# A change to a kernel

A Trainium2 kernel in raw Bass. Each change is traced through the code before it is run; then its result is given, and at the end why.

## The reference

~~~python
import numpy as np
import jax
import jax.numpy as jnp
def _softmax(x, axis=-1):
    return jax.nn.softmax(x, axis=axis)
def _gelu(x):
    return jax.nn.gelu(x, approximate=True)
def _silu(x):
    return jax.nn.silu(x)
def _sigmoid(x):
    return jax.nn.sigmoid(x)
def _layernorm(x, axis=-1, eps=1e-05):
    m = jnp.mean(x, axis=axis, keepdims=True)
    v = jnp.var(x, axis=axis, keepdims=True)
    return (x - m) / jnp.sqrt(v + eps)
def _scatter_add(tgt, idx, src, axis=0):
    return tgt.at[idx].add(src)
def _segment_sum(src, seg, n):
    return jax.ops.segment_sum(src, seg, n)
kernel_name = 'mk_prb_d1_jaxref_r8_2a11e2'
def setup_inputs(seed: int=0):
    np.random.seed(seed)
    _w = jnp.asarray
    def _L0_attn_setup():
        import jax, jax.numpy as jnp
        import numpy as np
        NUM_HEADS = 16
        def _rope_tables(seq_len, head_dim, dtype):
            pos = jnp.arange(seq_len, dtype=jnp.float32)
            inv = jnp.power(10000.0, -2.0 * jnp.arange(head_dim // 2, dtype=jnp.float32) / head_dim)
            ang = pos[:, None] * inv[None, :]
            cos = jnp.repeat(jnp.cos(ang), 2, axis=-1).astype(dtype)
            sin = jnp.repeat(jnp.sin(ang), 2, axis=-1).astype(dtype)
            return (cos[None, None], sin[None, None])
        def _rotate_half_interleaved(x):
            x2 = jnp.stack([-x[..., 1::2], x[..., ::2]], axis=-1)
            return x2.reshape(x.shape)
        key = jax.random.key(seed)
        k0, k1, k2, k3 = jax.random.split(key, 4)
        B, N, C = (2, 256, 128)
        s = 1.0 / np.sqrt(C)
        return {'x': jax.random.normal(k0, (B, N, C), dtype=jnp.float32), 'Wq': jax.random.normal(k1, (C, C), dtype=jnp.float32) * s, 'Wk': jax.random.normal(k2, (C, C), dtype=jnp.float32) * s, 'Wv': jax.random.normal(k3, (C, C), dtype=jnp.float32) * s}
    _L0_attn_in = _L0_attn_setup()
    def _L0_ffn_setup():
        import jax, jax.numpy as jnp
        import numpy as np
        B, S, E, H, NE, TOP_K = (4, 256, 128, 256, 8, 2)
        key = jax.random.key(seed)
        ks = jax.random.split(key, 5)
        s = 0.02
        return {'x': jax.random.normal(ks[0], (B, S, E), jnp.float32), 'w1': jax.random.normal(ks[1], (NE, E, H), jnp.float32) * s, 'b1': jnp.zeros((NE, H), jnp.float32), 'w2': jax.random.normal(ks[2], (NE, H, H), jnp.float32) * s, 'b2': jnp.zeros((NE, H), jnp.float32), 'w3': jax.random.normal(ks[3], (NE, H, E), jnp.float32) * s, 'b3': jnp.zeros((NE, E), jnp.float32), 'gate_w': jax.random.normal(ks[4], (E, NE), jnp.float32) * s, 'gate_b': jnp.zeros((NE,), jnp.float32)}
    _L0_ffn_in = _L0_ffn_setup()
    _d = {'L0_attn_x': _L0_attn_in['x'], 'L0_attn_Wq': _L0_attn_in['Wq'], 'L0_attn_Wk': _L0_attn_in['Wk'], 'L0_attn_Wv': _L0_attn_in['Wv'], 'L0_ffn_w1': _L0_ffn_in['w1'], 'L0_ffn_b1': _L0_ffn_in['b1'], 'L0_ffn_w2': _L0_ffn_in['w2'], 'L0_ffn_b2': _L0_ffn_in['b2'], 'L0_ffn_w3': _L0_ffn_in['w3'], 'L0_ffn_b3': _L0_ffn_in['b3'], 'L0_ffn_gate_w': _L0_ffn_in['gate_w'], 'L0_ffn_gate_b': _L0_ffn_in['gate_b']}
    _x0 = _d['L0_attn_x']
    _d['L0_attn_x'] = jax.random.normal(jax.random.fold_in(jax.random.key(seed), 1), (4, 1024, 128), dtype=_x0.dtype)
    del _x0
    return _d
def reference(L0_attn_x, L0_attn_Wq, L0_attn_Wk, L0_attn_Wv, L0_ffn_w1, L0_ffn_b1, L0_ffn_w2, L0_ffn_b2, L0_ffn_w3, L0_ffn_b3, L0_ffn_gate_w, L0_ffn_gate_b):
    def _L0_attn_ref(x, Wq, Wk, Wv):
        import jax, jax.numpy as jnp
        import numpy as np
        NUM_HEADS = 16
        def _rope_tables(seq_len, head_dim, dtype):
            pos = jnp.arange(seq_len, dtype=jnp.float32)
            inv = jnp.power(10000.0, -2.0 * jnp.arange(head_dim // 2, dtype=jnp.float32) / head_dim)
            ang = pos[:, None] * inv[None, :]
            cos = jnp.repeat(jnp.cos(ang), 2, axis=-1).astype(dtype)
            sin = jnp.repeat(jnp.sin(ang), 2, axis=-1).astype(dtype)
            return (cos[None, None], sin[None, None])
        def _rotate_half_interleaved(x):
            x2 = jnp.stack([-x[..., 1::2], x[..., ::2]], axis=-1)
            return x2.reshape(x.shape)
        B, N, C = x.shape
        H = NUM_HEADS
        D = C // H
        scale = D ** (-0.5)
        def heads(y):
            return y.reshape(B, N, H, D).transpose(0, 2, 1, 3)
        q = heads(x @ Wq.T)
        k = heads(x @ Wk.T)
        v = heads(x @ Wv.T)
        cos, sin = _rope_tables(N, D, x.dtype)
        q = q * cos + _rotate_half_interleaved(q) * sin
        k = k * cos + _rotate_half_interleaved(k) * sin
        attn = jnp.einsum('bhnd,bhmd->bhnm', q, k) * scale
        attn = jax.nn.softmax(attn, axis=-1)
        out = jnp.einsum('bhnm,bhmd->bhnd', attn, v)
        return out.transpose(0, 2, 1, 3).reshape(B, N, C)
    def _L0_ffn_ref(x, w1, b1, w2, b2, w3, b3, gate_w, gate_b):
        import jax, jax.numpy as jnp
        import numpy as np
        B, S, E, H, NE, TOP_K = (4, 256, 128, 256, 8, 2)
        gate_weights = jax.nn.softmax(x @ gate_w + gate_b, axis=-1)
        topk_vals, topk_idx = jax.lax.top_k(gate_weights, TOP_K)
        h = jax.nn.gelu(jnp.einsum('bse,neh->bsnh', x, w1) + b1, approximate=False)
        h = jax.nn.gelu(jnp.einsum('bsnh,nhk->bsnk', h, w2) + b2, approximate=False)
        expert_out = jnp.einsum('bsnh,nhe->bsne', h, w3) + b3
        gathered = jnp.take_along_axis(expert_out, topk_idx[..., None], axis=2)
        return jnp.sum(topk_vals[..., None] * gathered, axis=2)
    x = L0_attn_x
    xn = _layernorm(x, axis=-1)
    x = x + _L0_attn_ref(xn, L0_attn_Wq, L0_attn_Wk, L0_attn_Wv) + _L0_ffn_ref(xn, L0_ffn_w1, L0_ffn_b1, L0_ffn_w2, L0_ffn_b2, L0_ffn_w3, L0_ffn_b3, L0_ffn_gate_w, L0_ffn_gate_b)
    return x
_drawn_inputs = setup_inputs
def setup_inputs(seed=0):
    import zlib
    import numpy as np
    out = dict(_drawn_inputs(seed))
    spreads = {'L0_ffn_b1': (0.0, 0.8),
     'L0_ffn_b2': (0.0, 0.8),
     'L0_ffn_b3': (0.0, 0.333),
     'L0_ffn_gate_b': (0.0, 0.47)}
    factors = {'L0_ffn_w1': 8.0, 'L0_ffn_w2': 8.0, 'L0_ffn_w3': 8.0, 'L0_ffn_gate_w': 2.893}
    for name, (base, spread) in spreads.items():
        noise = np.random.default_rng([zlib.crc32(name.encode()), seed]).standard_normal(out[name].shape)
        drawn = base * np.exp(spread * noise) if base else spread * noise
        out[name] = jnp.asarray(drawn.astype(out[name].dtype))
    for name, factor in factors.items():
        out[name] = (out[name] * factor).astype(out[name].dtype)
    return out
~~~

## The kernel

This version passes the check below. Parts that the changes do not touch are left out, as marked.

~~~python
import concourse.bass as bass
from concourse import mybir
from contextlib import ExitStack
F32 = mybir.dt.float32
F32R = mybir.dt.float32r
I32 = mybir.dt.int32
U32 = mybir.dt.uint32
ACT = mybir.ActivationFunctionType
ALU = mybir.AluOpType
AX = mybir.AxisListType
P = 128
B, N, C = 4, 1024, 128
# ... lines 13 to 16 left out
TILES = B * N // P
BT = N // P
HALF = N // 2
MT = N // P
# ... lines 21 to 29 stand in the diff
GROUPS = 2 * HALF_GROUPS
KEYS_READ = HALF_GROUPS + (MT * HG // 2 - 1) // 3 + 1
# ... lines 32 to 36 left out
GATHER = 5
SAFE_SCORE = 60.0
# ... lines 39 to 50 stand in the diff
def block_ending_in(g):
    for mt, h in heads_of(g):
# ... lines 53 to 65 left out
def plan_jobs():
# ... lines 67 to 84 left out
        for part in range(2):
# ... lines 86 to 88 left out
    jobs.update((divmod(n, BLOCKS), job) for n, job in turns.items())
    return jobs, {divmod(n, BLOCKS): g for n, g in joins.items()}
# ... lines 91 to 97 stand in the diff
STAGED = (11, 13)
def aux_of_turn(t, half):
# ... lines 100 to 102 left out
def build(nc, x, Wq, Wk, Wv, w1, b1, w2, b2, w3, b3, gw, gb, rope_cos, rope_sin, consts, out):
    ctx = ExitStack()
    with ctx:
        def sb(name, shape, dt=F32):
            return ctx.enter_context(nc.sbuf_tensor(name, shape, dt))
        def sem(name):
            return ctx.enter_context(nc.semaphore(name))
# ... lines 110 to 117 stand in the diff
        attn_all = sb("attn_all", [P, STEPS, BT, HG * D])
        cst = sb("cst", [P, CST])
        ident, before, ones = cst[:, 0:P], cst[:, P:2 * P], cst[:, 2 * P:3 * P]
        prefer = cst[:, 384:392]
# ... lines 122 to 127 stand in the diff
        probs = sb("probs", [P, PROB_RING, HG, HALF])
        o_sb = sb("o_sb", [P, HALF])
# ... lines 130 to 133 left out
        expert_i = sb("expert_i", [P, 40], I32)
# ... lines 135 to 137 left out
        zeros = sb("zeros", [P, HALF // 2])
# ... lines 139 to 148 left out
        mean = sb("mean", [P, TILES])
        std = sb("std", [P, 4, TILES])
# ... lines 151 to 157 stand in the diff
        def square_of(g):
            if g % 4 < 2:
# ... lines 160 to 164 left out
        def part(lo, size):
            return work[:, lo:lo + size]
# ... lines 167 to 169 left out
        w_st = part(0, 2 * WCOLS).rearrange("p (a n) -> p a n", a=2)
        w1_sb = w_st[:, :, 0:HID]
# ... lines 172 to 178 stand in the diff
        b3_sb = part(6144, E_ * C).rearrange("p (e c) -> p e c", e=E_)
        b3_st = part(7168, 2 * C).rearrange("p (a c) -> p a c", a=2)
        b12_st = part(7424, 8).rearrange("p (a l h) -> p a l h", a=2, l=2)
# ... lines 182 to 195 left out
        y_ps = [bank(6), bank(7)]
        h1_ps, h2_ps = [bank(2), bank(3)], [bank(4), bank(5)]
        names = """x_loaded0 x_loaded0b x_loaded1 x_loaded2 x_loaded3 small_loaded gate_loaded rope_loaded0 rope_loaded1 bias_loaded
# ... lines 199 to 214 stand in the diff
        def _(sp):
            xv = x.rearrange("b (k p) c -> p b k c", p=P)
            for k in range(2):
                sp.dma_start(x_all[:, 4 * k:4 * k + 4, :], xv[:, 0, 4 * k:4 * k + 4]).then_inc(S[("x_loaded0", "x_loaded0b")[k]], 16)
            for m in range(2):
# ... lines 220 to 222 left out
                if m == 0:
# ... lines 224 to 226 left out
                    sp.dma_start(wvg[:, C:VG], gw).then_inc(S["gate_loaded"], 16)
# ... lines 228 to 231 left out
            def wait_parts(g):
                u = g % 2
                sp.wait_ge(hi_made[u], g // 2 + 1)
                sp.wait_ge(again_made[u], g // 2 + 1)
                sp.wait_ge(lo_made[u], g // 2 + 1)
            def store_parts(g):
                b, m, u = g // 4, g // 2 % 2, g % 2
                wait_parts(g)
                sp.dma_start((k_d, q_d)[u][b * G * P:(b + 1) * G * P, m * HALF:(m + 1) * HALF],
                             parts[:, g % 4].bitcast(F32)).then_inc(parts_stored[g % 4], 16)
# ... lines 242 to 246 left out
            def load_half(dst, src, t, half, signal):
                cols = slice(half * HALF, (half + 1) * HALF)
                sp.dma_start(dst[:, cols].bitcast(F32), src[bass.ds(t * P, P), cols]).then_inc(signal, 16)
# ... lines 250 to 258 left out
            def load_expert(e):
                sp.dma_start(w_all[:, e, 0:HID], w1[e]).then_inc(S["w_loaded"], 16)
                sp.dma_start(w_all[:, e, HID:3 * HID].rearrange("p (k n) -> p k n", k=2),
# ... lines 262 to 274 stand in the diff
                sp.wait_ge(rot_made[u], g // 2)
                sp.wait_ge(hi_made[u], g // 2)
                for odd in range(2):
                    sp.dma_start(t_sin[odd:P:2, u, :], rot[1 - odd:P:2, u, :]).then_inc(exchanged[u], 16)
            def stored_before(t, *slots):
                if t == 1 or t % G == 0:
                    for k in slots:
                        sp.wait_ge(parts_stored[k], 16 * (t // G + 1))
            for t in range(SPLIT):
                for j in range(BLOCKS):
# ... lines 285 to 292 left out
                        load_half(q_st, q_d, t + 1, 0, S["q0_loaded"])
                    if j == 3 * BLOCKS // 4:
# ... lines 295 to 304 stand in the diff
                        store_parts(g)
                    job = JOBS.get((t, j), ("none",))
                    if job[0] == "plain" and job[2]:
                        exchange_rows(job[1])
                    if t * BLOCKS + j == EXPERT_LOADS[0]:
                        for u in range(2):
                            sp.wait_ge(hi_made[u], 2 * B)
                            sp.wait_ge(sq_made[u], 2 * B)
                        sp.dma_start(b3_sb.rearrange("p e c -> p (e c)"),
                                     b3.rearrange("(a e) c -> a (e c)", a=1).partition_broadcast(P)).then_inc(S["bias_loaded"], 16)
                        for k in range(4):
                            sp.wait_ge(parts_stored[k], 16 * B)
                    if t * BLOCKS + j in EXPERT_LOADS:
                        sp.wait_ge(S["scores_done"], group_units(t) + j * GROUPS // BLOCKS)
                        load_expert(EXPERT_LOADS.index(t * BLOCKS + j))
# ... lines 320 to 333 stand in the diff
                sp.wait_ge(S["scores_done"], group_units(t) + KEYS_READ)
# ... lines 335 to 342 left out
            with sp.If(sp.value_load(flag_i[0:1, 0:1], min_val=0, max_val=1)):
# ... lines 344 to 348 left out
                sp.wait_ge(S["out_stored"], 16 * (B + 1))
# ... lines 350 to 352 left out
                sp.wait_ge(S["fb_stored"], 16 * B)
            sp.wait_ge(S["out_stored"], 16 * (B + 1))
        @block.gpsimd
        def _(pool):
# ... lines 357 to 389 left out
            nc.gpsimd.tensor_copy(high(3), rot[:, 1, :]).then_inc(hi_made[1], 1)
# ... lines 391 to 393 left out
            def block_done(n):
                pool.wait_ge(S["pv_done"], BLOCKS + n)
            def scatter(i):
                for c in range(2):
                    nc.gpsimd.indirect_dma_start(
                        out=slots_x_d, out_offset=bass.IndirectOffsetOnAxis(ap=slot_i[:, c, i:i + 1].bitcast(U32), axis=0),
                        in_=xn_all[:, i, :], in_offset=None).then_inc(S["x_scattered"], 16)
            starts = plan_scatter()
            assert max(starts) <= (SPLIT - 1) * BLOCKS + MT + 2
            for t in range(SPLIT):
                for j in range(BLOCKS):
# ... lines 405 to 422 stand in the diff
                if i >= 1:
# ... lines 424 to 432 left out
        def _(act):
            for k, w in enumerate((Wq, Wk, Wv)):
                act.dma_start(w_raw[:, k * C:(k + 1) * C], w).then_inc(S["small_loaded"], 16)
            act.dma_start(cst[:], consts).then_inc(S["small_loaded"], 16)
            act.wait_ge(S["stats_made"], 1)
            nc.scalar.activation(std[:, 0, 0:BT], std[:, 1, 0:BT], ACT.Sqrt).then_inc(S["std_made"], 1)
            act.wait_ge(S["zero_made"], 1)
            nc.scalar.activation(fb[:, 3:4], zeros[:, 0:1], ACT.Exp)
            act.wait_ge(S["wT_made"], 1)
            for k in range(2):
                src = o_ps[:, k * C:(k + 1) * C]
# ... lines 444 to 472 left out
            def attention_exps(t):
                for u in range(UNITS):
                    j, pair = divmod(u, 2)
# ... lines 476 to 483 left out
            def group_exps(t, phase, first=False):
                for g in range(GROUPS):
                    if isinstance(t, int) and (t, g) == ROUTE_EXP:
                        act.wait_ge(S["max_made"], 1)
                        nc.scalar.activation(rt[:, 1], rt[:, 0], ACT.Exp).then_inc(S["exp_made"], 1)
                    act.wait_ge(S["scores_done"], group_units(t) + (g + 1))
                    if g >= GROUP_RING:
                        act.wait_ge(S["pv_done"], t * BLOCKS + (BLOCKS + blocks_full(g - GROUP_RING)))
                    elif first:
                        act.wait_ge(S["pv_done"], t * BLOCKS + BLOCKS)
                    elif isinstance(t, int) and t == GROUPED:
                        act.wait_ge(S["pv_done"], t * BLOCKS + (BLOCKS - PROB_RING + (3 * g + 2) // HG + 1))
                    else:
                        act.wait_ge(S["pv_done"], t * BLOCKS + blocks_full(g - GROUP_RING + GROUPS))
# ... lines 498 to 500 left out
                                         ACT.Exp, scale=SCALE).then_inc(S["exp_done"], 1)
# ... lines 502 to 517 stand in the diff
                group_exps(i * 2, 0)
                group_exps(i * 2 + 1, 1)
            act.wait_ge(S["flag_made"], 1)
            with act.If(act.value_load(flag_i[0:1, 0:1], min_val=0, max_val=1)):
                with act.Fori(0, STEPS) as t:
                    for n in range(HG * MT):
                        act.wait_ge(S["fb_shift"], t * (HG * MT) + (n + 1))
                        nc.scalar.activation(probs[:, 0, 0:2, :].rearrange("p h n -> p (h n)"), score_ps[0], ACT.Exp,
                                             scale=SCALE, bias=fb[:, 1:2]).then_inc(S["fb_exp"], 1)
        @block.vector
        def _(dve):
            dve.sem_inc(S["y_made"], 2)
            links = {}
            def link(ins, chain="dve_chain"):
                links[chain] = links.get(chain, 0) + 1
                ins.then_inc(S[chain], 1)
                dve.wait_ge(S[chain], links[chain])
# ... lines 535 to 647 left out
            def join_parts(g, stage):
# ... lines 649 to 655 left out
                elif stage == 1:
                    dve.wait_ge(hi_made[u], g // 2 + 1)
                    nc.vector.tensor_tensor(low(g), rot[:, u, :], high(g).bitcast(F32), ALU.subtract).then_inc(lo_made[u], 1)
                    nc.vector.tensor_copy(high(g, 1), high(g)).then_inc(again_made[u], 1)
                else:
                    dve.wait_ge(S["aux_done"], AUX[("norm", g // 4 - 1)] + 1)
                    nc.vector.tensor_tensor(square_of(g), rot[:, u, :], rot[:, u, :], ALU.mult).then_inc(sq_made[u], 1)
            def copy_o(t, half):
                dve.wait_ge(S["pv_done"], t * BLOCKS + (BLOCKS + (half + 1) * MT))
                nc.vector.tensor_copy(o_sb[:], o_ps).then_inc(S["o_copied"], 1)
            def normalise(t, half):
# ... lines 667 to 670 left out
                nc.vector.tensor_tensor(attn_all[:, bass.ds(t, 1), 4 * half:4 * half + 4, :].rearrange("p a k (h d) -> p (a k h) d", d=D),
                                        o[:, :, 0:D], o_rec[:].rearrange("p (a b) -> p a b", b=1).to_broadcast([P, 4 * HG, D]),
                                        ALU.mult).then_inc(S["aux_read"], 1)
# ... lines 674 to 676 left out
            def route(n):
                prefer_b = prefer.rearrange("p (a e) -> p a e", a=1).to_broadcast([P, TILES, E_])
# ... lines 679 to 685 stand in the diff
                    nc.vector.tensor_tensor(rt[:, 0], logits[:], per_tile(rs[:, 0]), ALU.subtract).then_inc(S["max_made"], 1)
                elif n == 1:
                    dve.wait_ge(S["exp_made"], 1)
# ... lines 689 to 708 left out
                elif n == 8:
                    nc.vector.tensor_tensor(rt[:, 8], rt[:, 4], rt[:, 5], ALU.add).then_inc(S["masks_made"], 1)
# ... lines 711 to 717 left out
                elif n == 10:
                    for e in range(E_ // 2, E_):
                        ins = nc.vector.tensor_tensor_scan(rt[:, 10, :, e], rt[:, 7, :, e], rt[:, 9, :, e], 0.0, ALU.mult, ALU.add)
# ... lines 721 to 748 stand in the diff
                dve.wait_ge(S["aux_done"], n + 1)
                nc.vector.tensor_copy(rt[:, 11], aux_ps[:, 0:TILES * E_].rearrange("p (k e) -> p k e", e=E_))
                nc.vector.tensor_copy(rt[:, 9], aux_ps[:, TILES * E_:2 * TILES * E_].rearrange("p (k e) -> p k e", e=E_))\
                    .then_inc(S["aux_read"], 1)
            def make_flag():
# ... lines 754 to 759 left out
                link(nc.vector.tensor_reduce(bound_row[:, 0:1], tops[:, :, 0:16], AX.XY, ALU.max))
                link(nc.vector.tensor_scalar(bound_row[:, 1:2], bound_row[:, 0:1], (SAFE_SCORE / SCALE) ** 2, None, ALU.is_le))
# ... lines 762 to 773 stand in the diff
                if not first:
                    dve.wait_ge(S["g2_done"], j - 1)
                nc.vector.tensor_copy(b12_st[:, par], b12[:, :, bass.ds(e, 1), :].rearrange("p l a h -> p l (a h)"))
                nc.vector.tensor_copy(w_st[:, par, 0:3 * HID], w_all[:, bass.ds(e, 1), 0:3 * HID].rearrange("p a n -> p (a n)"))\
                    .then_inc(S["wa_made"], 1)
            def stage_back(j, par, e, first=False):
                if not first:
                    dve.wait_ge(S["l3_done"], j - 1)
                    dve.wait_ge(S["y_made"], j + 1)
# ... lines 783 to 795 stand in the diff
                        copy_o(t - 1, 1)
# ... lines 797 to 826 left out
                    if t == SPLIT - 1 and j in STAGED:
                        n = STAGED.index(j)
                        dve.wait_ge(S["w_loaded"], 16 * 3 * E_)
                        dve.wait_ge(S["bias_loaded"], 16)
                        e = expert_of(n)
                        stage_front(n, n, e, True)
# ... lines 833 to 858 stand in the diff
                else:
# ... lines 860 to 868 left out
            def finish_rows(tile, tiles):
                b, k = tile // BT, tile % BT
                def rows(a):
# ... lines 872 to 916 left out
        def _(pe):
# ... lines 918 to 1019 left out
            def turn(t, half):
                free_aux(aux_of_turn(t, half))
                pe.wait_ge(S["o_copied"], t * 2 + (half + 1))
# ... lines 1023 to 1046 stand in the diff
                ins.then_inc(S["l3_done"], 1)
            def extra_piece(t, j):
# ... lines 1049 to 1064 left out
            def group_scores(t, g, first=False):
                half = g // HALF_GROUPS
                pairs = heads_of(g)
# ... lines 1068 to 1123 left out
            for t in range(GROUPED):
                for j in range(BLOCKS):
# ... lines 1126 to 1135 left out
                    values(t, j, first=(t == 0 and j == 0))
# ... lines 1137 to 1154 stand in the diff
                step(i * 2 + 1, 1)
            step(STEPS - 2, 0)
# ... lines 1157 to 1185 left out
def _constants():
    import numpy as np
    d = np.arange(C) % D
    inv = np.power(np.float32(10000.0), (np.float32(-2.0) * np.arange(D // 2, dtype=np.float32) / np.float32(D)).astype(np.float32))
    ang = (np.arange(N, dtype=np.float32)[:, None] * inv.astype(np.float32)[None, :]).astype(np.float32)
# ... lines 1191 to 1203 stand in the diff
    import numpy as _np
    import concourse.bacc as _bacc
# ... lines 1206 to 1220 left out
~~~

## The check

Each version is built for the chip and then run in the instruction-level simulator with its race detector on. The run must end, and the outputs must be finite and agree with the reference within bounds. A version can fail by a data race, a semaphore race, a deadlock, NaN or inf, wrong values, a read of memory that it has not written, or a refusal by the build. The simulator fills memory that was never written with NaN and refuses most reads of bytes that still belong to an earlier tile.

## Change 1, to the kernel above

~~~diff
--- before.py
+++ after.py
@@ -21,9 +21,15 @@
 SCALE = float(D) ** -0.5
 EPS = 1e-5
 E_, HID = 8, 256
-ST = 256
-SLOT_TILES = (2 * B * N + E_ * (ST - 1)) // ST
-SLOT_ROOM = SLOT_TILES + 1
+UNIT = 128
+ST = 2 * UNIT
+UNIT_ROOM = (2 * B * N + E_ * (UNIT - 1)) // UNIT
+PAIRS = 2 * B * N // ST
+SINGLES = UNIT_ROOM - 2 * PAIRS
+SLOT_TILES = PAIRS + SINGLES
+CYCLE = 12
+CYCLES = (SLOT_TILES - 3) // CYCLE
+ZERO_PIECES = -(-UNIT_ROOM // 16)
 UNITS = 2 * MT * 2
 BLOCKS = 2 * MT
 HALF_GROUPS = -(-MT * HG // 3)
@@ -39,12 +45,18 @@
 ROWS = 4 * D
 WCOLS = 4 * HID
 VG = C + E_
-CST = 3 * P + 8 + 40 + 32 + 32
+CST = 3 * P + 8 + 40 + 32 + 32 + 40
 RSQRT_GUESS = 0x5F3759DF
 WARM = 10
 WARM_AGAIN = 4
 WARM_LATE = (3, 1)
 FIRST_SCATTER = 66
+def slot_tile(i, n):
+    singles = (n + 6) // 6
+    if n % 6 == 5:
+        return i * CYCLE + (n + 2), 1, i * 2 + (2 * PAIRS + singles)
+    return i * CYCLE + (n + 2), 2, i * (CYCLE - 2) * 2 + (n + 2 - singles) * 2
+TILE_ORDER = [slot_tile(i, n) for i in range(CYCLES) for n in range(-2 if i == 0 else 0, CYCLE)] + [slot_tile(CYCLES, 0)]
 def heads_of(g):
     r = g % HALF_GROUPS
     return [divmod(n, HG) for n in range(3 * r, min(3 * r + 3, MT * HG))]
@@ -91,7 +103,7 @@
 JOBS, JOINS = plan_jobs()
 AUX = {job: n for n, job in enumerate([JOBS[p] for p in sorted(JOBS)] + [("turn", SPLIT - 1, 1)])}
 ROUTE_EXP = (2, 7)
-ROUTE = {divmod(block, BLOCKS): n for n, block in enumerate((35, 40, 41, 43, 47, 49, 51, 52, 53, 54, 55, 56, 58, 60, 61, 62, 63, 65, 66))}
+ROUTE = {divmod(block, BLOCKS): n for n, block in enumerate((35, 40, 41, 43, 47, 49, 51, 52, 53, 54, 55, 56, 57, 58, 59, 60, 61, 62, 63, 65, 66))}
 def plan_scatter():
     return {FIRST_SCATTER + 9 * i // 4: i for i in range(TILES)}
 EXPERT_LOADS = tuple(BLOCKS * (SPLIT - 2) + n for n in (13, 14, 17, 18, 19, 20, 21, 22))
@@ -110,8 +122,8 @@
         def dram(name, shape, dt=F32):
             return nc.dram_tensor(name, shape, dt, kind="Internal").ap()
         q_d, k_d = dram("q_d", (STEPS * P, N)), dram("k_d", (STEPS * P, N))
-        slots_x_d = dram("slots_x_d", (SLOT_ROOM * ST, C))
-        slots_y_d = dram("slots_y_d", (SLOT_TILES * ST, C))
+        slots_x_d = dram("slots_x_d", (ZERO_PIECES * 16 * UNIT, C))
+        slots_y_d = dram("slots_y_d", (UNIT_ROOM * UNIT, C))
         x_all = sb("x_all", [P, TILES, C])
         xn_all = sb("xn_all", [P, TILES, C])
         v_all = sb("v_all", [P, STEPS, MT, HG * D])
@@ -122,6 +134,7 @@
         iota_tile = cst[:, 392:432]
         iota_fill = cst[:, 432:464]
         head_of = cst[:, 464:496]
+        odd_tile = cst[:, 496:536]
         k_st = sb("k_st", [P, N], F32R)
         q_st = sb("q_st", [P, N], F32R)
         v_st = sb("v_st", [P, MT, HG, 32])
@@ -151,7 +164,7 @@
         rt = sb("rt", [P, 12, TILES, E_])
         rs = sb("rs", [P, 8, TILES])
         rcmp = sb("rcmp", [P, 40, E_])
-        r8 = sb("r8", [P, 4, E_])
+        r8 = sb("r8", [P, 12, E_])
         fb = sb("fb", [P, 4])
         def high(g, copy=0):
             return parts[:, g % 4, (0, (1, 2)[g % 2])[copy], :]
@@ -172,7 +185,7 @@
         w2_sb = w_st[:, :, HID:3 * HID].rearrange("p a (k n) -> p a k n", k=2)
         w3_sb = w_st[:, :, 3 * HID:WCOLS].rearrange("p a (k n) -> p a k n", k=2)
         w_all = parts[:].bitcast(F32).rearrange("p g s n -> p (g s n)").rearrange("p (e n) -> p e n", e=E_)
-        xs_sb = part(2048, 1024).rearrange("p (a k n) -> p a k n", a=2, k=2)
+        xs_sb = part(2048, 1024).rearrange("p (q n) -> p q n", q=4)
         xsT = part(3072, 512).rearrange("p (a n) -> p a n", a=2)
         h1, h2 = (part(lo, 1024).rearrange("p (a k n) -> p a k n", a=2, k=2) for lo in (3584, 4608))
         y_sb = part(5632, 512).rearrange("p (a k c) -> p a k c", a=2, k=2)
@@ -199,16 +212,16 @@
             wT_made wT_copied stats_made std_made rows_made batch_rows_made trans_done xnT0_made proj_done proj_read
             rot_made0 rot_made1 hi_made0 hi_made1 again_made0 again_made1 lo_made0 lo_made1 sq_made0 sq_made1 parts_stored0 parts_stored1 parts_stored2 parts_stored3
             exchanged0 exchanged1 parts_cleared k00_loaded v0_done v0_copied v0_read aux_done aux_read dve_chain dve_pro_chain
-            max_made exp_made masks_made routed zero_made x_zeroed x_scattered
+            max_made exp_made masks_made experts_made routed zero_made x_zeroed x_scattered
             st_init ka_loaded kb_loaded q0_loaded q1_loaded v_loaded scores_done exp_done pv_done
             o_copied norm_chain flag_made
-            w_loaded wa_made wb_made xs_in0 xs_in1 xsT_made
+            w_loaded wa_made wb_made xs_in0 xs_in1 xs_in2 xs_in3 xsT_made
             l1_done l2_done l3_done g1_done g2_done y_made y_stored0 y_stored1
             gathered combined comb_chain out_ready out_stored
             fb_loaded fb_v_loaded fb_scores fb_max fb_shift fb_exp fb_turned fb_copied fb_pv fb_chain fb_normed fb_ready fb_stored""".split()
         S = {n: sem(n) for n in names}
         parts_stored, rot_made, hi_made, again_made, lo_made, sq_made, y_stored, xs_in, rope_loaded, exchanged = (
-            [S[f"{n}{k}"] for k in range(4 if n == "parts_stored" else 2)] for n in ("parts_stored", "rot_made", "hi_made", "again_made", "lo_made", "sq_made", "y_stored",
+            [S[f"{n}{k}"] for k in range(4 if n in ("parts_stored", "xs_in") else 2)] for n in ("parts_stored", "rot_made", "hi_made", "again_made", "lo_made", "sq_made", "y_stored",
                                                        "xs_in", "rope_loaded", "exchanged"))
         block = ctx.enter_context(nc.Block())
         @block.sync
@@ -262,13 +275,15 @@
                              w2[e].rearrange("(k p) n -> p k n", p=P)).then_inc(S["w_loaded"], 16)
                 sp.dma_start(w_all[:, e, 3 * HID:WCOLS].rearrange("p (k n) -> p k n", k=2),
                              w3[e].rearrange("(k p) n -> p k n", p=P)).then_inc(S["w_loaded"], 16)
-            def load_rows(pair, par, first=False):
+            def load_rows(i, n, first=False):
+                j, units, unit = slot_tile(i, n)
+                q = (n + 2) % 4
                 if not first:
-                    sp.wait_ge(S["xsT_made"], pair * 2 - 2)
+                    sp.wait_ge(S["xsT_made"], j - 3)
                 for c in range(4):
-                    sp.dma_start(xs_sb[32 * c:32 * c + 32, par].rearrange("r k (t c) -> r (k t) c", c=32),
-                                 slots_x_d[bass.ds(pair * (2 * ST), 2 * ST), 32 * c:32 * c + 32].rearrange("(t r) c -> r t c", r=32))\
-                        .then_inc(xs_in[par], 16)
+                    sp.dma_start(xs_sb[32 * c:32 * c + 32, q, 0:units * UNIT].rearrange("r (t c) -> r t c", c=32),
+                                 slots_x_d[bass.ds(unit * UNIT, units * UNIT), 32 * c:32 * c + 32].rearrange("(t r) c -> r t c", r=32))\
+                        .then_inc(xs_in[q], 16)
             def exchange_rows(g):
                 u = g % 2
                 sp.wait_ge(S["aux_read"], AUX[("plain", g, 1)] + 1)
@@ -295,10 +310,10 @@
                         stored_before(t + 1, 0)
                         sp.wait_ge(S["scores_done"], group_units(t) + (KEYS_READ if t >= GROUPED else 3 * UNITS // 4))
                         load_half(k_st, k_d, t + 1, 0, S["ka_loaded"])
-                    if t == 1 and 2 <= j < 2 + SLOT_ROOM // 8:
+                    if t == 1 and 2 <= j < 2 + ZERO_PIECES:
                         r = j - 2
                         sp.wait_ge(S["scores_done"], t * UNITS + 2 * j)
-                        sp.dma_start(slots_x_d[r * 8 * ST:(r + 1) * 8 * ST, :].rearrange("(p a j) c -> p a (j c)", p=P, a=4),
+                        sp.dma_start(slots_x_d[r * 16 * UNIT:(r + 1) * 16 * UNIT, :].rearrange("(p a j) c -> p a (j c)", p=P, a=4),
                                      parts[:, :, 3, :].bitcast(F32)).then_inc(S["x_zeroed"], 16)
                     g = JOINS.get(divmod(t * BLOCKS + j - 3, BLOCKS))
                     if g is not None:
@@ -320,14 +335,17 @@
                     if (t, j) == (SPLIT - 1, MT + 2):
                         sp.wait_ge(S["aux_read"], AUX[("bound",)] + 1)
                         sp.wait_ge(S["x_scattered"], 16 * 2 * TILES)
-                        for n in range(2):
-                            load_rows(n, n, True)
+                        for n in range(-2, 2):
+                            load_rows(0, n, True)
             sp.wait_ge(S["scores_done"], group_units(SPLIT))
             load_half(k_st, k_d, SPLIT, 1, S["kb_loaded"])
             load_half(q_st, q_d, SPLIT, 1, S["q1_loaded"])
-            with sp.Fori(1, (SLOT_TILES + 1) // 4) as i:
-                load_rows(i * 2, 0)
-                load_rows(i * 2 + 1, 1)
+            for n in range(2, CYCLE):
+                load_rows(0, n)
+            with sp.Fori(1, CYCLES) as i:
+                for n in range(CYCLE):
+                    load_rows(i, n)
+            load_rows(CYCLES, 0)
             for t in range(SPLIT, STEPS - 1):
                 sp.wait_ge(S["scores_done"], group_units(t) + HALF_GROUPS)
                 load_half(q_st, q_d, t + 1, 0, S["q0_loaded"])
@@ -405,18 +423,21 @@
                     i = starts.get(t * BLOCKS + j)
                     if i is not None:
                         if i == 0:
-                            pool.wait_ge(S["x_zeroed"], 16 * (SLOT_ROOM // 8))
+                            pool.wait_ge(S["x_zeroed"], 16 * ZERO_PIECES)
                             pool.wait_ge(S["routed"], 1)
                         block_done(t * BLOCKS + j)
                         scatter(i)
-            def store_y(j, par):
+            def store_y(i, n):
+                j, units, unit = slot_tile(i, n)
                 pool.wait_ge(S["y_made"], j + 3)
-                pool.dma_start(slots_y_d[bass.ds(j * ST, ST), :].rearrange("(k p) c -> p k c", p=P),
-                               y_sb[:, par]).then_inc(y_stored[par], 16)
-            with pool.Fori(0, (SLOT_TILES - 1) // 2) as i:
-                store_y(i * 2, 0)
-                store_y(i * 2 + 1, 1)
-            store_y(SLOT_TILES - 1, 0)
+                pool.dma_start(slots_y_d[bass.ds(unit * UNIT, units * UNIT), :].rearrange("(k p) c -> p k c", p=P),
+                               y_sb[:, n % 2, 0:units]).then_inc(y_stored[n % 2], 16)
+            store_y(0, -2)
+            store_y(0, -1)
+            with pool.Fori(0, CYCLES) as i:
+                for n in range(CYCLE):
+                    store_y(i, n)
+            store_y(CYCLES, 0)
             pool.wait_ge(y_stored[0], 16 * ((SLOT_TILES + 1) // 2))
             pool.wait_ge(y_stored[1], 16 * (SLOT_TILES // 2))
             for i in range(STEPS - SPLIT):
@@ -502,16 +523,20 @@
             group_exps(GROUPED, 0)
             for t in range(GROUPED + 1, SPLIT):
                 group_exps(t, t % 2)
-            def gelus(j, par):
+            def gelus(i, tile):
+                j, units, _ = slot_tile(i, tile)
+                rows, par = slice(0, units * UNIT), tile % 2
                 for n, (ready, signal, src, dst) in enumerate((("l1_done", "g1_done", h1_ps, h1), ("l2_done", "g2_done", h2_ps, h2))):
                     for k in range(2):
                         act.wait_ge(S[ready], j * 2 + (k + 1))
-                        ins = nc.scalar.activation(dst[:, par, k, :], src[k][:, 0:ST], ACT.Gelu, bias=b12_st[:, par, n, k:k + 1])
+                        ins = nc.scalar.activation(dst[:, par, k, rows], src[k][:, rows], ACT.Gelu, bias=b12_st[:, par, n, k:k + 1])
                     ins.then_inc(S[signal], 1)
-            gelus(0, 0)
-            with act.Fori(0, (SLOT_TILES - 1) // 2) as i:
-                gelus(i * 2 + 1, 1)
-                gelus(i * 2 + 2, 0)
+            gelus(0, -2)
+            gelus(0, -1)
+            with act.Fori(0, CYCLES) as i:
+                for n in range(CYCLE):
+                    gelus(i, n)
+            gelus(CYCLES, 0)
             nc.scalar.activation(fb[:, 3:4], zeros[:, 0:1], ACT.Exp)
             group_exps(SPLIT, 1, True)
             with act.Fori((SPLIT + 1) // 2, STEPS // 2) as i:
@@ -679,7 +704,12 @@
                 fill_b = iota_fill.rearrange("p (k a) -> p k a", a=1).to_broadcast([P, TILES, E_])
                 count_b = rt[:, 10, TILES - 1:TILES, :].to_broadcast([P, TILES, E_])
                 tile_b = iota_tile.rearrange("p (k a) -> p k a", a=1).to_broadcast([P, 40, E_])
-                experts = rt[:, 0].rearrange("p k e -> p (k e)")[:, 0:40]
+                experts, singles = (rt[:, k].rearrange("p k e -> p (k e)")[:, 0:40] for k in (0, 2))
+                odd_tile_b = odd_tile.rearrange("p (k a) -> p k a", a=1).to_broadcast([P, 40, E_])
+                pairs, odd, pairs_to, odd_to, paired, base, shift = (r8[:, k:k + 1].rearrange("p a e -> p (a e)") for k in (0, 2, 3, 4, 7, 8, 11))
+                pairs_to_b, odd_to_b = (r8[:, k:k + 1].to_broadcast([P, 40, E_]) for k in (3, 4))
+                def per_expert(a):
+                    return a.rearrange("p (k e) -> p k e", k=1).to_broadcast([P, TILES, E_])
                 if n == 0:
                     dve.wait_ge(S["aux_read"], AUX[("values", B - 1, BT // 2 - 1)] + 1)
                     link(nc.vector.tensor_reduce(rs[:, 0], logits[:], AX.X, ALU.max))
@@ -721,28 +751,46 @@
                     link(ins)
                 elif n == 11:
                     link(nc.vector.tensor_tensor(rt[:, 6], count_b, fill_b, ALU.is_gt))
-                    link(nc.vector.tensor_reduce(r8[:, 0], rt[:, 6].rearrange("p k e -> p e k"), AX.X, ALU.add))
+                    nc.vector.tensor_reduce(pairs, rt[:, 6, 1::2, :].rearrange("p k e -> p e k"), AX.X, ALU.add)
+                    link(nc.vector.tensor_reduce(r8[:, 1], rt[:, 6, 0::2, :].rearrange("p k e -> p e k"), AX.X, ALU.add))
                 elif n == 12:
-                    link(nc.vector.tensor_tensor_scan(r8[:, 1], rcmp[:, 0, :], r8[:, 0], 0.0, ALU.mult, ALU.add))
-                    link(nc.vector.tensor_tensor(r8[:, 2], r8[:, 1], r8[:, 0], ALU.subtract))
-                    link(nc.vector.tensor_scalar(r8[:, 3], r8[:, 2], float(ST), None, ALU.mult))
+                    nc.vector.tensor_tensor_scan(pairs_to, rcmp[:, 0, :], pairs, 0.0, ALU.mult, ALU.add)
+                    link(nc.vector.tensor_tensor(odd, r8[:, 1], pairs, ALU.subtract))
+                    link(nc.vector.tensor_tensor_scan(odd_to, rcmp[:, 0, :], odd, 0.0, ALU.mult, ALU.add))
                 elif n == 13:
+                    nc.vector.tensor_tensor(r8[:, 5], pairs_to, pairs, ALU.subtract)
+                    nc.vector.tensor_scalar(paired, pairs, float(ST), None, ALU.mult)
+                    link(nc.vector.tensor_tensor(r8[:, 6], odd_to, odd, ALU.subtract))
+                    nc.vector.tensor_scalar(base, r8[:, 5], float(ST), None, ALU.mult)
+                    link(nc.vector.tensor_scalar(r8[:, 9], r8[:, 6], -float(UNIT), float(UNIT * (UNIT_ROOM - 1)), ALU.mult, ALU.add))
+                elif n == 14:
+                    link(nc.vector.tensor_tensor(r8[:, 10], r8[:, 9], paired, ALU.subtract))
+                    link(nc.vector.tensor_tensor(shift, r8[:, 10], base, ALU.subtract))
+                elif n == 15:
                     link(nc.vector.tensor_tensor(rt[:, 6], rt[:, 10], rt[:, 9], ALU.subtract))
                     link(nc.vector.tensor_tensor(rt[:, 7], rt[:, 6], rt[:, 11], ALU.add))
-                elif n == 14:
-                    link(nc.vector.tensor_tensor(rt[:, 6], rt[:, 7], r8[:, 3:4].to_broadcast([P, TILES, E_]), ALU.add))
-                    link(nc.vector.tensor_tensor(rt[:, 7], rt[:, 4], rt[:, 6], ALU.mult))
-                elif n == 15:
-                    link(nc.vector.tensor_reduce(rs[:, 4], rt[:, 7], AX.X, ALU.add))
-                    link(nc.vector.tensor_tensor(rt[:, 7], rt[:, 5], rt[:, 6], ALU.mult))
                 elif n == 16:
-                    link(nc.vector.tensor_reduce(rs[:, 5], rt[:, 7], AX.X, ALU.add))
+                    nc.vector.tensor_tensor(rt[:, 6], rt[:, 7], per_expert(base), ALU.add)
+                    link(nc.vector.tensor_tensor(rt[:, 9], rt[:, 7], per_expert(paired), ALU.is_ge))
+                    link(nc.vector.tensor_tensor(rt[:, 10], rt[:, 9], per_expert(shift), ALU.mult))
+                elif n == 17:
+                    link(nc.vector.tensor_tensor(rt[:, 9], rt[:, 6], rt[:, 10], ALU.add))
+                    nc.vector.tensor_tensor(rt[:, 7], rt[:, 4], rt[:, 9], ALU.mult)
+                    link(nc.vector.tensor_tensor(rt[:, 6], rt[:, 5], rt[:, 9], ALU.mult))
+                elif n == 18:
+                    nc.vector.tensor_reduce(rs[:, 4], rt[:, 7], AX.X, ALU.add)
+                    link(nc.vector.tensor_reduce(rs[:, 5], rt[:, 6], AX.X, ALU.add))
                     nc.vector.tensor_copy(slot_i[:], rs[:, 4:6]).then_inc(S["routed"], 1)
-                elif n == 17:
-                    link(nc.vector.tensor_tensor(rcmp[:], r8[:, 1:2].to_broadcast([P, 40, E_]), tile_b, ALU.is_le))
-                    link(nc.vector.tensor_reduce(experts, rcmp[:], AX.X, ALU.add))
-                elif n == 18:
-                    nc.vector.tensor_scalar(expert_i[:], experts, float(E_ - 1), None, ALU.min).then_inc(S["routed"], 1)
+                elif n == 19:
+                    link(nc.vector.tensor_tensor(rcmp[:], pairs_to_b, tile_b, ALU.is_le))
+                    nc.vector.tensor_reduce(experts, rcmp[:], AX.X, ALU.add).then_inc(S["experts_made"], 1)
+                    dve.wait_ge(S["experts_made"], 1)
+                    link(nc.vector.tensor_tensor(rcmp[:], odd_to_b, odd_tile_b, ALU.is_le))
+                elif n == 20:
+                    link(nc.vector.tensor_reduce(singles, rcmp[:], AX.X, ALU.add))
+                    link(nc.vector.tensor_tensor(rt[:, 1].rearrange("p k e -> p (k e)")[:, 0:40], experts, singles, ALU.min))
+                    nc.vector.tensor_scalar(expert_i[:], rt[:, 1].rearrange("p k e -> p (k e)")[:, 0:40], float(E_ - 1), None, ALU.min)\
+                        .then_inc(S["routed"], 1)
                     dve.wait_ge(S["routed"], 2)
             def read_counts():
                 n = AUX[("count",)]
@@ -762,12 +810,13 @@
                 nc.vector.tensor_scalar(flag_i[:], bound_row[:, 1:2], -1.0, 1.0, ALU.mult, ALU.add).then_inc(S["flag_made"], 1)
                 dve.wait_ge(S["flag_made"], 1)
                 nc.vector.tensor_copy(bound_row[:, 0:1], bound_row[:, 1:2]).then_inc(S["aux_read"], 1)
-            def turn_rows(j, par, pair, first=False):
-                if par == 0:
-                    dve.wait_ge(xs_in[pair], (j - 2 * pair) * 16 + 64)
+            def turn_rows(i, n, first=False):
+                j, units, _ = slot_tile(i, n)
+                q, rows = (n + 2) % 4, slice(0, units * UNIT)
+                dve.wait_ge(xs_in[q], i * (CYCLE * 16) + ((n + 2) // 4 * 64 + 64))
                 if not first:
                     dve.wait_ge(S["l1_done"], j * 2 - 2)
-                nc.vector.transpose(xsT[:, par, :], xs_sb[:, pair, par]).then_inc(S["xsT_made"], 1)
+                nc.vector.transpose(xsT[:, n % 2, rows], xs_sb[:, q, rows]).then_inc(S["xsT_made"], 1)
             def expert_of(j):
                 return dve.value_load(expert_i[0:1, bass.ds(j, 1)], min_val=0, max_val=E_ - 1)
             def stage_front(j, par, e, first=False):
@@ -783,13 +832,15 @@
                 nc.vector.tensor_copy(b3_st[:, par], b3_sb[:, bass.ds(e, 1), :].rearrange("p a c -> p (a c)"))
                 nc.vector.tensor_copy(w_st[:, par, 3 * HID:WCOLS], w_all[:, bass.ds(e, 1), 3 * HID:WCOLS].rearrange("p a n -> p (a n)"))\
                     .then_inc(S["wb_made"], 1)
-            def finish_y(j, par, first=False):
+            def finish_y(i, n, first=False):
+                j, units, _ = slot_tile(i, n)
+                par = n % 2
                 dve.wait_ge(S["l3_done"], j + 1)
                 dve.wait_ge(S["wb_made"], j + 1)
                 if not first:
                     dve.wait_ge(y_stored[par], (j - par) * 8)
-                nc.vector.tensor_tensor(y_sb[:, par], y_ps[par][:, 0:2 * C].rearrange("p (k c) -> p k c", c=C),
-                                        b3_st[:, par:par + 1, :].to_broadcast([P, 2, C]), ALU.add).then_inc(S["y_made"], 1)
+                nc.vector.tensor_tensor(y_sb[:, par, 0:units], y_ps[par][:, 0:units * C].rearrange("p (k c) -> p k c", c=C),
+                                        b3_st[:, par:par + 1, :].to_broadcast([P, units, C]), ALU.add).then_inc(S["y_made"], 1)
             for t in range(SPLIT):
                 for j in range(BLOCKS):
                     if j == 0 and t > 0:
@@ -833,26 +884,31 @@
                         stage_back(n, n, e, True)
                     if (t, j) in ROUTE:
                         route(ROUTE[(t, j)])
-            for n in range(2):
-                turn_rows(n, n, 0, True)
+            turn_rows(0, -2, True)
+            turn_rows(0, -1, True)
             copy_o(SPLIT - 1, 1)
             load_v(SPLIT, 1)
             normalise(SPLIT - 1, 1)
-            def expert_turn(j, n, first=False):
-                par = n % 2
-                e = expert_of(j + 2)
-                turn_rows(j + 2, par, (n + 2) // 2 % 2)
-                stage_front(j + 2, par, e)
-                finish_y(j, par, first)
-                stage_back(j + 2, par, e)
-            for n in range(4):
-                expert_turn(n, n, n < 2)
-            with dve.Fori(1, (SLOT_TILES - 3) // 4) as i:
-                for n in range(4):
-                    expert_turn(i * 4 + n, n)
-            expert_turn(SLOT_TILES - 3, 0)
-            finish_y(SLOT_TILES - 2, 1)
-            finish_y(SLOT_TILES - 1, 0)
+            def expert_turn(i, n, first=False):
+                j, par = slot_tile(i, n)[0], n % 2
+                e = expert_of(j)
+                turn_rows(i, n)
+                stage_front(j, par, e)
+                if n >= 2:
+                    finish_y(i, n - 2, first)
+                elif first:
+                    finish_y(0, n - 2, True)
+                else:
+                    finish_y(i - 1, n - 2 + CYCLE)
+                stage_back(j, par, e)
+            for n in range(CYCLE):
+                expert_turn(0, n, n < 2)
+            with dve.Fori(1, CYCLES) as i:
+                for n in range(CYCLE):
+                    expert_turn(i, n)
+            expert_turn(CYCLES, 0)
+            finish_y(CYCLES - 1, CYCLE - 1)
+            finish_y(CYCLES, 0)
             def combine(i, tiles=GATHER):
                 if isinstance(i, int):
                     dve.wait_ge(S["gathered"], 32 * (GATHER * i + tiles))
@@ -1023,24 +1079,28 @@
                 for k in range(4):
                     ins = nc.tensor.transpose(aux_ps[:, k * P:(k + 1) * P], o_sb[:, k * P:(k + 1) * P], ident)
                 ins.then_inc(S["aux_done"], 1)
-            def layer1(j, par):
+            def layer1(i, n):
+                j, units, _ = slot_tile(i, n)
                 pe.wait_ge(S["wa_made"], j + 1)
                 pe.wait_ge(S["xsT_made"], j + 1)
                 for m in range(2):
-                    nc.tensor.matmul(h1_ps[m][:, 0:ST], w1_sb[:, par, m * P:(m + 1) * P],
-                                     xsT[:, par, :], start=True, stop=True).then_inc(S["l1_done"], 1)
-            def layer2(j, par):
+                    nc.tensor.matmul(h1_ps[m][:, 0:units * UNIT], w1_sb[:, n % 2, m * P:(m + 1) * P],
+                                     xsT[:, n % 2, 0:units * UNIT], start=True, stop=True).then_inc(S["l1_done"], 1)
+            def layer2(i, n):
+                j, units, _ = slot_tile(i, n)
                 pe.wait_ge(S["g1_done"], j + 1)
                 for m in range(2):
                     for k in range(2):
-                        ins = nc.tensor.matmul(h2_ps[m][:, 0:ST], w2_sb[:, par, k, m * P:(m + 1) * P],
-                                               h1[:, par, k, :], start=(k == 0), stop=(k == 1))
+                        ins = nc.tensor.matmul(h2_ps[m][:, 0:units * UNIT], w2_sb[:, n % 2, k, m * P:(m + 1) * P],
+                                               h1[:, n % 2, k, 0:units * UNIT], start=(k == 0), stop=(k == 1))
                     ins.then_inc(S["l2_done"], 1)
-            def layer3(j, par):
+            def layer3(i, n):
+                j, units, _ = slot_tile(i, n)
+                par = n % 2
                 pe.wait_ge(S["wb_made"], j + 1)
                 pe.wait_ge(S["g2_done"], j + 1)
                 pe.wait_ge(S["y_made"], j + 1)
-                for m in range(2):
+                for m in range(units):
                     for k in range(2):
                         ins = nc.tensor.matmul(y_ps[par][:, m * C:(m + 1) * C], h2[:, par, k, m * P:(m + 1) * P],
                                                w3_sb[:, par, k, :], start=(k == 0), stop=(k == 1))
@@ -1137,18 +1197,27 @@
             for t in range(GROUPED, SPLIT):
                 step(t, t % 2, last=(t == SPLIT - 1), joined=(t == GROUPED))
             group_values(SPLIT - 1, BLOCKS - 1, (SPLIT - 1) % 2)
-            layer1(0, 0)
+            layer1(0, -2)
             turn(SPLIT - 1, 1)
-            layer2(0, 0)
+            layer2(0, -2)
             free_aux(len(AUX))
-            with pe.Fori(0, (SLOT_TILES - 1) // 2) as i:
-                for k in range(2):
-                    layer1(i * 2 + (1 + k), 1 - k)
-                    layer3(i * 2 + k, k)
-                    layer2(i * 2 + (1 + k), 1 - k)
+            layer1(0, -1)
+            layer3(0, -2)
+            layer2(0, -1)
+            with pe.Fori(0, CYCLES) as i:
+                for n in range(CYCLE):
+                    layer1(i, n)
+                    if n >= 1:
+                        layer3(i, n - 1)
+                    else:
+                        layer3(i - 1, CYCLE - 1)
+                    layer2(i, n)
+            layer1(CYCLES, 0)
+            layer3(CYCLES - 1, CYCLE - 1)
+            layer2(CYCLES, 0)
             pe.wait_ge(S["g1_done"], SLOT_TILES)
             group_scores(SPLIT, 0, first=True)
-            layer3(SLOT_TILES - 1, 0)
+            layer3(CYCLES, 0)
             step(SPLIT, 1, first=True)
             with pe.Fori((SPLIT + 1) // 2, STEPS // 2 - 1) as i:
                 step(i * 2, 0)
@@ -1191,13 +1260,15 @@
     cos, sin = np.cos(ang).astype(np.float32), np.sin(ang).astype(np.float32)
     rope_cos = np.ascontiguousarray(cos[:, d // 2].T)
     rope_sin = np.ascontiguousarray(sin[:, d // 2].T * np.where(d % 2, 1, -1).astype(np.float32)[:, None])
-    consts = np.zeros((P, 3 * P + 8 + 40 + 32 + 32), np.float32)
+    consts = np.zeros((P, CST), np.float32)
     consts[:, 0:P] = np.eye(P)
     consts[:, P:2 * P] = np.arange(P)[:, None] < np.arange(P)[None, :]
     consts[:, 2 * P:3 * P] = 1
     consts[:, 384:392] = E_ - np.arange(E_)
-    consts[:, 392:432] = np.arange(40)
-    consts[:, 432:464] = ST * np.arange(32)
+    for j, units, unit in TILE_ORDER:
+        consts[:, 392 + j] = unit // 2
+        consts[:, 496 + j] = 2 * B * N if units == 2 else UNIT_ROOM - 1 - unit
+    consts[:, 432:464] = UNIT * np.arange(32)
     consts[:, 464:480] = np.arange(P)[:, None] // D == np.arange(H)[None, :]
     return rope_cos, rope_sin, consts
 def kernel(**inputs):
~~~

### Trace

**Step 1, hunks in order.**
- Constants: `ST` splits into `UNIT`. `UNIT_ROOM` = (8192+1016)//128 = 71, `PAIRS` = 32, `SINGLES` = 7, `SLOT_TILES` = 39 as before, `CYCLES` = 3, `ZERO_PIECES` = 5.
- `CST` +40 with `odd_tile`; `slot_tile` and `TILE_ORDER` are new.
- `ROUTE` has 21 entries.
- DRAM slots are resized; `r8` grows to 12 rows; `xs_sb` becomes four slots.
- Semaphores `experts_made`, `xs_in2` and `xs_in3` are added.
- SP: `load_rows` per tile, zeroing bounds. Pool: `store_y`. ACT: `gelus`.
- DVE: `route` 11–20, `turn_rows`, `finish_y`, `expert_turn`. PE: `layer1` to `layer3` and the loop.
- Host: `consts` contents.

**Step 2, tile map.** For n=-2, unit is 0, two units, j=0. For n=-1, -1%6 is 5, so it is single: j=1, unit 64. For i=0, n=0..4 give units 2,4,..,10; n=5 gives 65; n=6..10 give 12..20; n=11 gives 66. For i=1, n=0 gives 20+2=22. Singles for i=1 are 67, 68, and for i=2 are 69, 70. (3,0) gives j=38, units 62 and 63. All 71 units appear exactly once, j runs 0..38, and n%2 equals j%2.

**Step 3, can routing put rows where no tile reads them with the right expert?** `rt[:, 6]` is count > 128k; the odd k sum to floor(u/2)=`pairs`, the even k to ceil(u/2), so `odd` is u%2. Rank r below `paired` goes to `base`+r. Otherwise `shift` gives 128·(70−odd before)+r−paired. Units total at most 71, so pairs from the bottom and singles from the top do not collide.
More than 32 pairs is possible (up to 35). Pair 32 then takes units 64 and 65, tiles j=1 and 7. Their `unit // 2` is 32, which names the right expert. The single search compares `odd_to` with 70−64=6; at most 5 odds remain, so it yields 8 and `ALU.min` keeps the pair's expert.
With eight odds, 2Σp+8 ≤ 71 gives Σp ≤ 31. The eighth lands in unit 63, inside pair tile 31. Both searches there give 8, and `float(E_ - 1)` clamps to 7, which is the owner. The arithmetic holds in all regimes.

**Step 4, `route` ordering.** In the changed steps the unlinked writes with no increment of their own are `pairs` (11), `pairs_to` (12), `r8[:, 5]` and `paired` (13), `base` (13), `rt[:, 6]` (16), `rt[:, 7]` (17) and `rs[:, 4]` (18). Can a reader run before them? Each has a later linked DVE instruction before its first reader. For example, `base` reads `r8[:, 5]` after the link of `r8[:, 6]`, and `shift` reads `base` after two further links. The Trainium skill on VectorE warns that its pipeline flush does not make a same-engine read after write safe, and that a semaphore or one intervening op does; here both lie between. ScalarE and VectorE queues are described as strict FIFO, so the later increment covers the earlier op. Step 17 overwrites `rt[:, 7]` and `rt[:, 6]` after step 16's links. In 19, `rcmp` is rewritten only after `dve.wait_ge(S["experts_made"], 1)`.

**Step 5, route operands and times.** `rt[:, 6, 1::2, :]` has 16 rows, reduced to [P,8]. `pairs_to_b` is [P,1,8] broadcast to [P,40,8]. `per_expert` makes [P,32,8]. All are FP32 in SBUF. Entry 15 sits at block 60, where old entry 13 was; entry 18 is at 63, before scatter at 66; entry 20 is at 66, before staging at block 11 of the last turn. `rt[:, 2]` and `rt[:, 1]` are reused as scratch. Whether a left-out line reads them later is not printed; the printed steps do not.

**Step 6, `load_rows` and `turn_rows`.** q=(n+2)%4 equals j%4 because 12 is a multiple of 4. Four DMAs add 64 per tile. The wait for j is 192i+64·((n+2)//4)+64 = 64·(j//4)+64: j=0 gives 64; j=14 (i=1, n=0, q=2) gives 192+64=256, its fourth load; j=38 gives 640, the tenth. Reuse waits `xsT_made` ≥ j−3, meaning tile j−4 was transposed, so increments of two loads on one semaphore never overlap. The full count of 16 per DMA is required, as the Trainium skill's DMA page demands. A single writes 128 columns and `rows` reads 128, so no unwritten columns are read. `l1_done` ≥ 2j−2 means tile j−2 released `xsT`.

**Step 7, coverage of loops.** SP: j=0..3, 4..13, then i=1,2 give 14..37, then 38. DVE: transposes 0,1; `expert_turn` 2..13, 14..37, 38. Its finishes trail by two: n=0, i=1 calls `finish_y(0, 10)`, j=12, correct for j=14. The tail finishes 37 and 38. Pool and ACT cover 0..38. Final waits 16·20 and 16·19 match the 20 even and 19 odd tiles.

**Step 8, PE first and last trips.** Before the loop: layers 1, 2 of 0, then layer 1 of 1, layer 3 of 0, layer 2 of 1. At i=0, n=0: layer 1 of j=2, `layer3(i - 1, CYCLE - 1)` with i−1=−1 gives j=−12+13=1, units 1, parity 1, matching tile −1. Its waits are 2. Is a negative intermediate refused? No printed line bounds it and the value itself is positive; the Trainium skill does not say. Last: layer 1 of 38, layer 3 of 37, layer 2 of 38, then layer 3 of 38.

**Step 9, PSUM and buffers.** `layer1` of j follows `layer2` of j−1, which waited `g1_done` ≥ j, so ACT has left banks 2 and 3. `layer2` of j follows `layer3` of j−1 waiting `g2_done` ≥ j. `layer3` waits `y_made` ≥ j+1: with the initial 2, that is the finish of j−2. Within `layer3` each m closes its two-matmul group before the next start, so clearing bank bits harms nothing; PSUM rule 2 permits this. For a single, m=1 is skipped and `finish_y` reads only `units*C`.

**Step 10, stores and deadlock.** `finish_y` waits `y_stored` ≥ 8(j−par): j=2 needs 16, one store; j=38 needs 304, nineteen stores. Correct. `stage_back` needs `y_made` ≥ j+1, supplied by the finish just before it. No engine waits on a later instruction of itself; SP's waits on `xsT_made` are met by DVE without further SP work beyond loads already issued.

**Step 11, host, DRAM and space.** The input tile `consts` uses `CST` = 536, slices 392+38 and 496+38 fit. Zeroing covers 80 units against 71 read. Every `slots_y_d` unit is stored. The gather lines are left out. SBUF grows 160+256 bytes per partition; the total cannot be formed.

**Step 12, forecast.** No fault was found. The riskiest access is the reuse of the four `xs_sb` slots, closed by `sp.wait_ge(S["xsT_made"], j - 3)`. What remains open is unseen use of `rt` rows and the builder's handling of larger loop bodies and of `i - 1`. A pass is expected.

Verdict before the run: it passes the check (chance of passing: 84 in 100).

### Result

The version passed the check.

## Why change 1 passed

A near version produced NaN or inf:

~~~text
NonfiniteError: slots_y_d has 512 nan elements, 3.125% of the runs that the gather moves
~~~

From that version to this one:

~~~diff
--- before.py
+++ after.py
@@ -55,5 +55,5 @@
     singles = (n + 6) // 6
     if n % 6 == 5:
-        return i * CYCLE + (n + 2), 1, i * 2 + (2 * PAIRS + singles - 1)
+        return i * CYCLE + (n + 2), 1, i * 2 + (2 * PAIRS + singles)
     return i * CYCLE + (n + 2), 2, i * (CYCLE - 2) * 2 + (n + 2 - singles) * 2
 TILE_ORDER = [slot_tile(i, n) for i in range(CYCLES) for n in range(-2 if i == 0 else 0, CYCLE)] + [slot_tile(CYCLES, 0)]
~~~

The tile map could break most easily. Routing (step 13) puts the first odd expert's leftover rows at `float(UNIT * (UNIT_ROOM - 1))`, the start of unit 70, and works down. `slots_y_d` has `UNIT_ROOM * UNIT` rows, filled only by `store_y` at the units that `slot_tile` returns.

`singles` is (n + 6)//6: 0 at n=-1, 1 at n=5, 2 at n=11. With `i * 2 + (2 * PAIRS + singles)` the singles are 64, then 65 and 66, 67 and 68, 69 and 70. The pairs cover 0 to 63, so all 71 units are stored.

In the near version `singles - 1` moves every single down by one: 63, 64, …, 69. Unit 63 is computed twice, by its own tile and by the last pair (62, 63), and unit 70 by none. `slots_y_d` keeps NaN there while routing still sends rows to it. The message fits: 512 of the gathered elements is 4 rows of `C` = 128, and 512 / 0.03125 = 16384, which is 128 such rows. That the 4 rows lie in unit 70 is likely; the message names only the tensor.

The deciding rule, that every unit routing may use must be stored by some tile, comes from the code; that the simulator fills memory that was never written with NaN is the check's.

On a chip. No chip run of this version is shown, and a pass in the simulator leaves that open.

The trace in hindsight. The forecast was right. Step 2 decided it: its enumeration ends with "69, 70" and "All 71 units appear exactly once", which is what the near version loses. Step 3 ties it to routing by placing singles from the top, and step 11 to the stores.

The recount agrees: 71 units, 39 tiles, 640 at j=38, 304 for the store wait of the last `finish_y`, 536 constant columns.

The pass settles for the build and simulator the doubts of step 8 about `layer3(i - 1, CYCLE - 1)` and of step 12 about larger loop bodies. The left-out later readers of `rt` and the gather (steps 5, 11) rested on unseen lines; this run met no fault there.

To carry over. When tiles of mixed size are laid from both ends of a buffer, list every unit that the index map yields, first and last included, and compare that set with every unit the routing can address.
